# A change to a kernel

A Trainium2 kernel in raw Bass. Each change is traced through the code before it is run; then its result is given, and at the end why.

## The inputs

From the reference program:

~~~python
kernel_name = 'mk_gps_d1_gnn_r16_8e442d'
~~~

The reference program's inputs, by name, type and shape:

~~~text
x: float32 [3125, 256]
src: int32 [50000]
dst: int32 [50000]
edge_type_3: int32 [50000]
L0_gnn_conv_w: float32 [3, 3, 256, 256]
L0_gnn_gru_wih: float32 [3, 768, 256]
L0_gnn_gru_whh: float32 [3, 768, 256]
L0_gnn_gru_bih: float32 [3, 768]
L0_gnn_gru_bhh: float32 [3, 768]
L0_gnn_ln_gamma: float32 [256]
L0_gnn_ln_beta: float32 [256]
L0_mix_Wqkv: float32 [768, 256]
L0_mix_bqkv: float32 [768]
L0_mix_Wproj: float32 [256, 256]
L0_mix_bproj: float32 [256]
L0_mix_temperature: float32 [1, 8, 1, 1]
L0_ffn_Wg: float32 [256, 8]
L0_ffn_bg: float32 [8]
L0_ffn_W1: float32 [8, 256, 1024]
L0_ffn_b1: float32 [8, 1024]
L0_ffn_W2: float32 [8, 1024, 256]
L0_ffn_b2: float32 [8, 256]
~~~

## The kernel

This version passes the check below. Parts that the changes do not touch are left out, as marked.

~~~python
import concourse.bass as bass
from concourse import mybir
from contextlib import ExitStack
F32 = mybir.dt.float32
F16 = mybir.dt.float16
BF16 = mybir.dt.bfloat16
I16 = mybir.dt.int16
I32 = mybir.dt.int32
ALU = mybir.AluOpType
ACT = mybir.ActivationFunctionType
AX = mybir.AxisListType
N, C, E = 3125, 256, 50000
STEPS, TYPES = 3, 3
P = 128
KC = C // P
PT = 112
TILES = 28
NP = PT * TILES
GW = 4 * PT
GROUPS = NP // GW
LAST = N - PT * (TILES - 1)
# ... lines 22 to 39 left out
HEADS, HD = 8, 32
ND = HD // 2 + 1
FEAT = ND * HD + HD + 1
FCH = (FEAT + P - 1) // P
FP = FCH * P
VD = HD + 1
SC = float(HD) ** 0.25
# ... lines 47 to 50 left out
def counted(eng, sem, base):
    count = [0]
    def step(ins):
        count[0] += 1
        ins.then_inc(sem, 1)
        eng.wait_ge(sem, base + count[0])
        return count[0]
    return step
def scoped(nc, ctx):
    mine = []
    def sem(name):
        mine.append(nc.alloc_semaphore(name))
        return mine[-1]
# ... lines 64 to 69 left out
    def sb(name, shape, dt=F32):
        return nc.alloc_sbuf_tensor(name, shape, dt)
    sem = nc.alloc_semaphore
# ... lines 73 to 77 left out
    sums = nc.dram_tensor("h_sums", [NP, C], F32).ap()
# ... lines 79 to 82 left out
    ident = sb("ident", [P, P])
    ones = sb("ones", [1, 512])
# ... lines 85 to 96 left out
        def _(e):
            e.memset(ident[:, :], 0.0).then_inc(s_z, 1)
            e.wait_ge(s_z, 1)
            e.affine_select(out=ident[:, :], in_=ident[:, :], compare_op=ALU.not_equal, fill=1.0,
                            base=0, pattern=[[-1, P]], channel_multiplier=1).then_inc(s_c, 1)
            e.memset(ones[:, :], 1.0).then_inc(s_c, 1)
            e.iota(iota_d[:, :], [[1, DT]], base=0, channel_multiplier=0).then_inc(s_c, 1)
        @block.vector
        def _(e):
            e.wait_ge(s_c, 3)
            for t in range(TYPES):
                e.tensor_scalar(iota_keys[:, t * DT:(t + 1) * DT], iota_d[:, :], TYPEKEY * t, None, ALU.add).then_inc(cdve, 1)
            e.wait_ge(cdve, 3)
    edge_tables(nc, A, ones, keys, bases, idx0, idx1, tab)
    with nc.sbuf_tensor("acc_mix", [PT, TILES, C], F32) as acc:
        with nc.sbuf_tensor("xnT", [P, KC, NP], F32) as xnT:
# ... lines 113 to 119 left out
def edge_tables(nc, A, ones, keys, bases, idx0, idx1, tab):
    with ExitStack() as ctx:
        sem = scoped(nc, ctx)
        def sb(name, shape, dt=F32):
            return ctx.enter_context(nc.sbuf_tensor(name, shape, dt))
        def ps(name, shape):
            return ctx.enter_context(nc.psum_tensor(name, shape, F32))
# ... lines 127 to 133 left out
        low, high, span = (sb(f"e_{n}", [1, NB]) for n in ("low", "high", "span"))
# ... lines 135 to 143 left out
        with nc.Block() as block:
# ... lines 145 to 155 left out
            def _(e):
                e.memset(anti[:, :], 0.0).then_inc(e_io, 1)
                e.wait_ge(e_io, 1)
                e.affine_select(out=anti[:, :], in_=anti[:, :], compare_op=ALU.not_equal, fill=1.0,
                                base=1 - P, pattern=[[1, P]], channel_multiplier=1).then_inc(e_io, 1)
# ... lines 161 to 223 left out
def normalise(nc, tag, acc, xnT, ident, load=None, rows=None, cols=None, keep=None):
    with ExitStack() as ctx:
        sem = scoped(nc, ctx)
# ... lines 227 to 231 left out
        xr = ctx.enter_context(nc.sbuf_tensor(f"{tag}_xr", [PT, 2, C], F32))
        pt = [ctx.enter_context(nc.psum_tensor(f"{tag}_pt{i}", [P, KC, 256], F32)) for i in range(2)]
        n_z, n_in, n_d, n_v, n_s, n_x, n_t, n_c, n_o, n_g, n_l, n_b = (sem(f"norm_{tag}_{n}") for n in (
            "zeroed", "loaded", "dve", "var", "std", "rows", "turned", "copied", "stored", "high", "low", "stats"))
        with nc.Block() as block:
            @block.vector
            def _(e):
# ... lines 239 to 252 left out
                with e.Fori(0, TILES // 2) as pair:
                    i = pair * 2
                    for b in range(2):
# ... lines 256 to 261 left out
                        if rows is not None:
                            e.wait_ge(n_g, i + b + 1)
                            e.tensor_tensor(gm[:, bass.ds(i + b, 1), C:2 * C].rearrange("p a c -> p (a c)"), xr[:, b, :],
                                            gm[:, bass.ds(i + b, 1), 0:C].rearrange("p a c -> p (a c)"), ALU.subtract).then_inc(n_l, 1)
            @block.scalar
            def _(e):
                e.wait_ge(n_v, 1)
                e.activation(std[:, :], rstd[:, :], ACT.Sqrt).then_inc(n_s, 1)
                if keep is not None:
                    e.sem_inc(n_g, 2)
                with e.Fori(0, TILES // 2) as pair:
                    i = pair * 2
                    for b in range(2):
                        e.wait_ge(n_x, i + b + 1)
                        if rows is not None:
                            e.activation(gm[:, bass.ds(i + b, 1), 0:C].rearrange("p a c -> p (a c)"), xr[:, b, :], ACT.Copy).then_inc(n_g, 1)
                        if keep is not None:
                            e.activation(keep[:, bass.ds(i + b, 1), :].rearrange("p a c -> p (a c)"), xr[:, b, :], ACT.Copy).then_inc(n_g, 1)
                        e.wait_ge(n_t, i + b + 3)
                        e.activation(xnT[:, :, bass.ds((i + b) * PT, PT)], pt[b][:, :, 0:PT], ACT.Copy).then_inc(n_c, 1)
            @block.tensor
            def _(e):
                e.sem_inc(n_c, 2)
                e.sem_inc(n_t, 2)
                with e.Fori(0, TILES // 2) as pair:
                    i = pair * 2
                    for b in range(2):
                        e.wait_ge(n_x, i + b + 1)
                        e.wait_ge(n_c, i + b + 1)
                        for k in range(KC):
                            last = e.transpose(pt[b][:, k, 0:PT], xr[:, b, k * P:(k + 1) * P], ident[0:PT, 0:PT])
                        last.then_inc(n_t, 1)
            @block.sync
            def _(e):
                if load is not None:
# ... lines 297 to 299 left out
                    e.dma_start(acc[0:LAST, TILES - 1, :], load[n:N, :]).then_inc(n_in, 16)
                    e.wait_ge(n_l, TILES)
                    e.dma_start(rows.rearrange("(i p) c -> p i c", p=PT), gm[:, :, :]).then_inc(n_o, 16)
                    e.wait_ge(n_c, TILES + 2)
                    e.dma_start(cols, xnT[:, :, :]).then_inc(n_o, 16)
                    e.wait_ge(n_o, 32)
def mix(nc, A, acc, xnT, ident, ones):
    with ExitStack() as ctx:
        m_parts = ctx.enter_context(nc.sbuf_tensor("moments", [P, HEADS * FCH, 3, VD], BF16))
        qT = [ctx.enter_context(nc.sbuf_tensor(f"q_cols{i}", [P, KC, NP], F16)) for i in range(2)]
        mix_moments(nc, A, xnT, ident, ones, m_parts, qT)
        yo = ctx.enter_context(nc.sbuf_tensor("mix_y", [PT, TILES, C], F32))
        mix_queries(nc, ident, m_parts, qT, yo)
        mix_project(nc, A, acc, ident, ones, yo)
def mix_moments(nc, A, xnT, ident, ones, m_parts, qT):
    with ExitStack() as ctx:
        sem = scoped(nc, ctx)
        def sb(name, shape, dt=F32):
# ... lines 318 to 509 stand in the diff
                step(e.tensor_tensor(M[:, :, :], M[:, :, :], m_parts[:, :, 0, :], ALU.subtract))
                step(e.tensor_copy(m_parts[:, :, 1, :], M[:, :, :]))
                step(e.tensor_tensor(m_parts[:, :, 2, :], M[:, :, :], m_parts[:, :, 1, :], ALU.subtract))
def mix_queries(nc, ident, m_parts, qT, yo):
    with ExitStack() as ctx:
        sem = scoped(nc, ctx)
        def sb(name, shape, dt=F32):
            return ctx.enter_context(nc.sbuf_tensor(f"mq_{name}", shape, dt))
        def ps(name, shape):
            return ctx.enter_context(nc.psum_tensor(f"mq_{name}", shape, F32))
        HPC = P // HD
        wrap = sb("wrap", [P, HPC, HD + HD // 2])
        sel = sb("sel", [P, HPC, FP], F16)
        rep = sb("rep", [P, HPC, P], F16)
        ones_row = sb("ones_row", [1, GW], F16)
        one_rows = sb("one_rows", [1, P], F16)
        a = [sb(f"a{b}", [P, GW]) for b in range(2)]
        F = [sb(f"F{c}", [P, GW]) for c in range(FCH)]
        zero = sb("zero", [1, P], F16)
        zero_y = sb("zero_y", [1, 4 * 3 * VD], F16)
        Fh = [[sb(f"Fh{b}{c}", [P, GW], F16) for c in range(FCH)] for b in range(2)]
        Fl = [[sb(f"Fl{b}{c}", [P, GW], F16) for c in range(FCH)] for b in range(2)]
        yr = sb("yr", [PT, 4, 1])
        ysum = sb("ysum", [PT, 4, VD])
        pa = ps("pa", [P, GW])
        pb = [ps(f"pb{c}", [P, GW]) for c in range(FCH)]
        py = [ps(f"py{b}", [PT, 4, 3, VD]) for b in range(2)]
        S = {n: sem(f"mq_{n}") for n in ("set", "ready", "a", "a_out", "b", "feat", "f_hi", "f_lo", "f_lo_pool", "y", "recip", "y_out")}
        TURNS = GROUPS * HEADS
        ON_POOL = (0, 1, 3)
        ON_DVE = [c for c in range(FCH) if c not in ON_POOL]
        def rows(c):
            return 2 * HD if c == FCH - 1 else P
        def turns(body, lead):
            def run(e):
                if lead:
                    lead(e, 0, 0)
                with e.Fori(0, TURNS // 2 - 1) as p:
# ... lines 548 to 552 left out
        with nc.Block() as block:
            @block.vector
            def _(e):
# ... lines 556 to 561 left out
                win = bass.AP(wrap[:, :, :].tensor, wrap[:, :, :].offset, [list(w4[0]), [HD + HD // 2, HPC], [1, ND], [1, HD]])
# ... lines 563 to 575 left out
                e.sem_inc(S["f_lo"], len(ON_DVE))
                e.sem_inc(S["feat"], FCH + 1)
                e.sem_inc(S["y_out"], 2)
                def low(e, w, b, c):
                    e.wait_ge(S["f_hi"], w * FCH + c + 1 + FCH)
                    e.wait_ge(S["y"], w + 1)
                    e.tensor_tensor(Fl[b][c][0:rows(c), :], F[c][0:rows(c), :], Fh[b][c][0:rows(c), :], ALU.subtract).then_inc(S["f_lo"], 1)
                def features(e, w, b):
# ... lines 584 to 592 left out
                        e.tensor_tensor(F[c][0:rows(c), :], a[b][0:rows(c), :], pb[c][0:rows(c), :], ALU.mult).then_inc(S["feat"], 1)
# ... lines 594 to 611 left out
            def _(e):
                e.sem_inc(S["a_out"], 1)
                e.sem_inc(S["f_hi"], FCH)
                def high(e, w, b):
# ... lines 616 to 622 left out
                def body(e, w, b, more):
                    if more:
                        high(e, w + 1, 1 - b)
                turns(body, high)(e)
            @block.gpsimd
            def _(e):
                e.sem_inc(S["f_lo_pool"], len(ON_POOL))
                def low(e, w, b):
                    for c in ON_POOL:
                        e.wait_ge(S["f_hi"], w * FCH + c + 1 + FCH)
                        e.wait_ge(S["y"], w + 1)
                        e.tensor_tensor(Fl[b][c][0:rows(c), :], F[c][0:rows(c), :], Fh[b][c][0:rows(c), :], ALU.subtract).then_inc(S["f_lo_pool"], 1)
                def body(e, w, b, more):
                    if more:
                        low(e, w + 1, 1 - b)
                turns(body, low)(e)
            @block.tensor
            def _(e):
# ... lines 641 to 645 left out
                def factor(e, w, bank, s, o, last_chunk):
                    g, h = w // HEADS, w % HEADS
                    for i in range(2):
                        mm = e.matmul(bank[:, :], s[:, bass.ds(h % HPC, 1), o:o + P].rearrange("p a c -> p (a c)"),
                                      qT[i][:, bass.ds(h // HPC, 1), bass.ds(g * GW, GW)].rearrange("p a c -> p (a c)"),
                                      start=(i == 0), stop=(i == 1 and not last_chunk))
                    if last_chunk:
                        mm = e.matmul(bank[:, :], one_rows[:, :], ones_row[:, :], start=False, stop=True)
# ... lines 654 to 686 left out
def mix_project(nc, A, acc, ident, ones, yo):
    with ExitStack() as ctx:
        sem = scoped(nc, ctx)
        def sb(name, shape, dt=F32):
            return ctx.enter_context(nc.sbuf_tensor(f"mp_{name}", shape, dt))
        def ps(name, shape):
            return ctx.enter_context(nc.psum_tensor(f"mp_{name}", shape, F32))
# ... lines 694 to 699 left out
        S = {n: sem(f"mp_{n}") for n in ("in", "ys", "turned", "yT", "sum", "added")}
        PAIRS = TILES // 2
        def tiles(body):
            def run(e):
                with e.Fori(0, PAIRS - 1) as p:
                    for b in range(2):
                        body(e, p * 2 + b, b, True)
                body(e, TILES - 2, 0, True)
                body(e, TILES - 1, 1, False)
            return run
        with nc.Block() as block:
            @block.sync
            def _(e):
                e.dma_start(wp[:, :, :], A["WprojT"].rearrange("(k p) n -> p k n", p=P)).then_inc(S["in"], 16)
                e.dma_start(bp[:, :], A["L0_mix_bproj"].rearrange("(a n) -> a n", a=1)).then_inc(S["in"], 16)
# ... lines 715 to 719 left out
                def body(e, i, b, more):
                    if more:
                        turn(e, i + 1, 1 - b)
                    e.wait_ge(S["turned"], i + 3)
                    e.wait_ge(S["sum"], i + 1)
                    e.activation(yT[b][:, :, :], pt[b][:, :, :], ACT.Copy).then_inc(S["yT"], 1)
# ... lines 726 to 729 left out
                e.sem_inc(S["turned"], 2)
# ... lines 731 to 752 left out
                def body(e, i, b, more):
                    e.wait_ge(S["sum"], i + 3)
                    r = acc[:, bass.ds(i, 1), :].rearrange("p a c -> p (a c)")
                    e.tensor_tensor(r, r, po[b][:, :], ALU.add).then_inc(S["added"], 1)
# ... lines 757 to 759 left out
        sem = scoped(nc, ctx)
# ... lines 761 to 810 left out
        def sb(name, shape, dt=F32):
            return ctx.enter_context(nc.sbuf_tensor(f"g_{name}", shape, dt))
# ... lines 813 to 831 left out
        sem = scoped(nc, ctx)
        def sb(name, shape, dt=F32):
            return ctx.enter_context(nc.sbuf_tensor(f"g{s}_{name}", shape, dt))
        def ps(name, shape):
            return ctx.enter_context(nc.psum_tensor(f"g{s}_{name}", shape, F32))
        names = ("w_in", "b_in", "set", "onehot", "batch", "added", "tables", "paced", "cleared", "ended", "pr", "pz", "pi", "ph", "r", "z", "t1", "t2", "n", "d",
                 "dz", "hnew", "turn", "rows_hi", "rows_lo", "hsum", "row_store", "col_store", "base_in")
        S = {n: sem(f"g{s}_{n}") for n in names}
# ... lines 840 to 844 left out
        base = sb("base", [P, KC, GW]) if last_step else None
# ... lines 846 to 1077 left out
                    e.tensor_tensor(brz[:, :, :], bi[:, :, :], bh[:, :, :], ALU.add).then_inc(S["set"], 1)
                else:
                    e.sem_inc(S["set"], 1)
# ... lines 1081 to 1109 left out
        sem = scoped(nc, ctx)
        def sb(name, shape, dt=F32):
            return ctx.enter_context(nc.sbuf_tensor(f"go_{name}", shape, dt))
        gm = sb("sums", [PT, TILES, C])
# ... lines 1114 to 1124 left out
            def _(e):
                e.dma_start(gm[:, :, :], sums.rearrange("(i p) c -> p i c", p=PT)).then_inc(o_gm, 16)
                e.dma_start(gam[:, :], A["L0_gnn_ln_gamma"].rearrange("(a c) -> a c", a=1).to_broadcast([PT, C])).then_inc(o_in, 16)
                e.dma_start(bet[:, :], A["L0_gnn_ln_beta"].rearrange("(a c) -> a c", a=1).to_broadcast([PT, C])).then_inc(o_in, 16)
                e.dma_start(acc[:, :, :], acc_rows.rearrange("(i p) c -> p i c", p=PT)).then_inc(o_acc, 16)
            @block.scalar
            def _(e):
                e.wait_ge(o_v, 1)
                e.activation(std[:, :], rstd[:, :], ACT.Sqrt).then_inc(o_s, 1)
# ... lines 1134 to 1174 left out
        sem = scoped(nc, ctx)
        def sb(name, shape, dt=F32):
            return ctx.enter_context(nc.sbuf_tensor(f"fg_{name}", shape, dt))
        wg, bg = sb("wg", [P, KC, XPT]), sb("bg", [1, XPT])
        none = sb("none", [P, C])
        xs = [sb(f"xs{b}", [P, KC, PT]) for b in range(2)]
# ... lines 1181 to 1201 left out
            def _(e):
                e.iota(io_i[:, :], [[1, XPT]], base=0, channel_multiplier=0).then_inc(f_io, 1)
# ... lines 1204 to 1249 left out
        sem = scoped(nc, ctx)
        def sb(name, shape, dt=F32):
            return ctx.enter_context(nc.sbuf_tensor(f"fr_{name}", shape, dt))
        io_i, io = sb("io_i", [PT, XPT], I32), sb("io", [PT, XPT])
        before = sb("before", [PT, PT])
        column = sb("column", [PT, 1])
# ... lines 1256 to 1258 left out
        run = sb("run", [1, TILES + 1, XPT])
        count_i, count = sb("count_i", [1, XPT], I32), sb("count", [1, XPT])
        start = sb("start", [1, XPT + 1])
        base = sb("base", [1, XPT])
        offset = sb("offset", [1, TILES, XPT])
# ... lines 1264 to 1313 left out
            def _(e):
                e.wait_ge(r_taken, 1)
                flat = taken[:, :, :].rearrange("p t x -> p (t x)")
                e.matmul(pc[:, :], column[:, :], flat, start=True, stop=True).then_inc(r_count, 1)
                e.matmul(pr[:, :], before[:, :], flat, start=True, stop=False)
                e.wait_ge(r_off, 1)
                e.matmul(pr[:, :], ones[0:1, 0:PT], offset[:, :, :].rearrange("p t x -> p (t x)"), start=False, stop=True).then_inc(r_rank, 1)
def ffn_turn(nc, ident, slots_in, slotsT):
    with ExitStack() as ctx:
        sem = scoped(nc, ctx)
        PART = 8
        LOADS = SLOTS // P // PART
        xr = [ctx.enter_context(nc.sbuf_tensor(f"ft_x{b}", [P, PART, C], F32)) for b in range(2)]
        pt = [ctx.enter_context(nc.psum_tensor(f"ft_p{b}", [P, KC, 2 * P], F32)) for b in range(2)]
        loaded = [sem(f"ft_loaded{b}") for b in range(2)]
        turned, copied = sem("ft_turned"), sem("ft_copied")
        H = PART // 2
        with nc.Block() as block:
            @block.sync
            def _(e):
                with e.Fori(0, LOADS // 2) as pair:
                    for b in range(2):
                        n = pair * 2 + b
                        e.wait_ge(turned, n * H + H)
                        e.dma_start(xr[b][:, :, :], slots_in[bass.ds(n * PART * P, PART * P), :].rearrange("(a p) c -> p a c", p=P)).then_inc(loaded[b], 16)
            @block.tensor
            def _(e):
                e.sem_inc(turned, 2 * H)
                e.sem_inc(copied, 2)
                with e.Fori(0, LOADS // 2) as pair:
                    for b in range(2):
                        n = pair * 2 + b
                        e.wait_ge(loaded[b], pair * 16 + 16)
                        for q in range(H):
                            e.wait_ge(copied, n * H + q + 1)
                            for k in range(KC):
                                for a in range(2):
                                    mm = e.transpose(pt[q % 2][:, k, a * P:(a + 1) * P], xr[b][:, 2 * q + a, k * P:(k + 1) * P], ident[:, :])
                            mm.then_inc(turned, 1)
            @block.scalar
            def _(e):
                with e.Fori(0, LOADS) as n:
                    for q in range(H):
                        e.wait_ge(turned, n * H + q + 1 + 2 * H)
                        e.activation(slotsT[:, :, bass.ds(n * (PART * P) + q * 2 * P, 2 * P)], pt[q % 2][:, :, :], ACT.Copy).then_inc(copied, 1)
def ffn_experts(nc, A, slotsT, first_tile, slots_out):
    with ExitStack() as ctx:
        sem = scoped(nc, ctx)
        def sb(name, shape, dt=F32):
            return ctx.enter_context(nc.sbuf_tensor(f"f_{name}", shape, dt))
# ... lines 1364 to 1369 left out
        p1 = [ctx.enter_context(nc.psum_tensor(f"f_p1{i}", [P, ST], F32)) for i in range(4)]
        p2 = [ctx.enter_context(nc.psum_tensor(f"f_p2{i}", [P, C], F32)) for i in range(2)]
        x_in = [sem(f"ffn_weights{i}") for i in range(2)]
        x_st = [sem(f"ffn_stored{i}") for i in range(2)]
        x_b, x_p1, x_h, x_p2, x_y, x_done = (sem(f"ffn_{n}") for n in ("bias", "hidden_sum", "hidden", "expert_sum", "rows", "expert_done"))
        NFT = SLOTS // ST
        def tiles(e, x):
            t0 = e.value_load(first_tile[0:1, x:x + 1], min_val=0, max_val=NFT - 1)
            t1 = e.value_load(first_tile[0:1, x + 1:x + 2], min_val=1, max_val=NFT)
            return e.Fori(t0, t1)
        with nc.Block() as block:
# ... lines 1381 to 1398 left out
            def _(e):
# ... lines 1400 to 1402 left out
                for x in range(XPT):
                    e.wait_ge(x_in[x % 2], 32 * (x // 2 + 1))
                    with tiles(e, x) as t:
                        for m in range(HC):
                            e.wait_ge(x_h, t * HC + m + 1)
                            for k in range(KC):
                                mm = e.matmul(p1[m % 4][:, :], w1[:, x % 2, k, m * P:(m + 1) * P], slotsT[:, k, bass.ds(t * ST, ST)], start=(k == 0), stop=(k == KC - 1))
                            mm.then_inc(x_p1, 1)
                        e.wait_ge(x_h, (t + 1) * HC + 4)
                        for c in range(2):
                            e.wait_ge(x_y, t * 2 + c + 1)
                            for m in range(HC):
                                mm = e.matmul(p2[c][:, :], hid[:, m, c * P:(c + 1) * P], w2[:, x % 2, m, :], start=(m == 0), stop=(m == HC - 1))
# ... lines 1416 to 1428 left out
            def _(e):
# ... lines 1430 to 1432 left out
                for x in range(XPT):
                    with tiles(e, x) as t:
                        for c in range(2):
                            e.wait_ge(x_p2, t * 2 + c + 1 + 2)
                            e.wait_ge(x_st[c], t * 16 + 16)
                            e.tensor_tensor(ys[:, c, :], p2[c][:, :], b2[:, x, :], ALU.add).then_inc(x_y, 1)
# ... lines 1439 to 1442 left out
def ffn_combine(nc, acc, choice, pos, slots_out, out):
    with ExitStack() as ctx:
        sem = scoped(nc, ctx)
        RING = 8
        y = [ctx.enter_context(nc.sbuf_tensor(f"fc_y{r}", [PT, C], F32)) for r in range(RING)]
        used, c_o = sem("fc_used"), sem("fc_stored")
        landed = [nc.alloc_semaphore(f"fc_landed{r}") for r in range(RING)]
        with nc.Block() as block:
            @block.gpsimd
            def _(e):
                for n in range(2 * TILES):
                    if n >= RING:
                        e.wait_ge(used, n - RING + 1)
                    e.indirect_dma_start(y[n % RING][:, :], None, slots_out, bass.IndirectOffsetOnAxis(ap=pos[:, n % 2, n // 2:n // 2 + 1], axis=0)).then_inc(landed[n % RING], 16)
            @block.vector
            def _(e):
                for n in range(2 * TILES):
# ... lines 1460 to 1462 left out
                    e.scalar_tensor_tensor(out=acc[:, n // 2, :], in0=y[n % RING][:, :], scalar=choice[:, n // 2, 2 + n % 2:3 + n % 2],
                                           in1=acc[:, n // 2, :], op0=ALU.mult, op1=ALU.add).then_inc(used, 1)
            @block.sync
            def _(e):
# ... lines 1467 to 1471 left out
                e.dma_start(out[h * PT:n, :].rearrange("(i p) c -> p i c", p=PT), acc[:, h:TILES - 1, :]).then_inc(c_o, 16)
                e.dma_start(out[n:N, :], acc[0:LAST, TILES - 1, :]).then_inc(c_o, 16)
                e.wait_ge(c_o, 48)
def kernel(**inputs):
    import numpy as _np
    import concourse.bacc as _bacc
    from concourse import mybir as _mybir
    from concourse.bass_utils import run_bass_kernel_spmd as _run
    i = {k: _np.asarray(v) for k, v in inputs.items()}
    laid = {n: i[n] for n in ("x", "src", "dst", "edge_type_3", "L0_gnn_ln_gamma", "L0_gnn_ln_beta", "L0_mix_bqkv",
                              "L0_mix_bproj", "L0_mix_temperature", "L0_ffn_Wg", "L0_ffn_bg", "L0_ffn_W1",
                              "L0_ffn_W2", "L0_ffn_b2")}
    laid["convT"] = i["L0_gnn_conv_w"].transpose(0, 1, 3, 2)
    laid["wihT"] = i["L0_gnn_gru_wih"].transpose(0, 2, 1)
    laid["whhT"] = i["L0_gnn_gru_whh"].transpose(0, 2, 1)
# ... lines 1487 to 1492 stand in the diff
    arrays, A = {}, {}
    for name, a in laid.items():
        a = _np.ascontiguousarray(a)
        arrays[f"in_{name}"] = a
        A[name] = nc.dram_tensor(f"in_{name}", a.shape, _mybir.dt.from_np(a.dtype), kind="ExternalInput").ap()
    A["out"] = nc.dram_tensor("out_0", (3125, 256), F32, kind="ExternalOutput").ap()
    gps_layer_kernel(nc, A)
    r = _run(nc, [arrays], core_ids=[0])
    return r.results[0]["out_0"]
~~~

## The check

Each version is built for the chip and then run in the instruction-level simulator with its race detector on. The run must end, and the outputs must be finite and agree with the reference within bounds. A version can fail by a data race, a semaphore race, a deadlock, NaN or inf, wrong values, a read of memory that it has not written, or a refusal by the build. The simulator fills memory that was never written with NaN and refuses most reads of bytes that still belong to an earlier tile. The race detector takes semaphore waits and drains, with what follows from them, as order. Queue order serves between TensorE's matmuls and transposes, except in the row-tile case below; on another engine it does not order a compute instruction's write after an earlier compute instruction's read, whatever the distance. It also counts as data races, when nothing orders them, two engines on one PSUM bank and 32-partition quadrant, reads included; two matmuls from different row tiles of one tiling mode into one bank and quadrant; and two Pool instructions in which different Q7 cores both read or both write the same 16 partitions, the cores being counted from each operand's start partition. A wait on an engine's compute instruction covers its earlier compute instructions. Most reads of SBUF or PSUM bytes last written under another tensor's name are refused, padding included.

## Change 1, to the kernel above

~~~diff
--- before.py
+++ after.py
@@ -318,192 +318,274 @@
             return ctx.enter_context(nc.sbuf_tensor(f"mk_{name}", shape, dt))
         def ps(name, shape):
             return ctx.enter_context(nc.psum_tensor(f"mk_{name}", shape, F32))
+        NF = ND * HD + HD
+        NW = NF + 1
+        HH = HEADS // 2
         w = sb("w", [P, KC, 3 * C])
-        wb = sb("wb", [1, 3 * C])
+        bq = sb("bq", [P, KC])
+        bkv = sb("bkv", [3, 2 * C])
+        part = [sb(f"part{i}", [3, 2 * C], BF16) for i in range(3)]
+        left = sb("left", [3, 2 * C])
+        three = sb("three", [3, 2 * C])
+        bias3 = sb("bias3", [3, 2 * C], BF16)
+        ones3 = sb("ones3", [3, PT], BF16)
+        block_sum = sb("block_sum", [P, P // HD])
+        block_ones = sb("block_ones", [P, P // HD, HD])
         temp = sb("temp", [P, HEADS])
         tsq = sb("tsq", [P, HEADS])
         factor = sb("factor", [P, HEADS, FCH])
         M = sb("M", [P, HEADS * FCH, VD])
-        mask = sb("mask", [PT, TILES])
-        xs = [sb(f"xs{b}", [P, KC, PT]) for b in range(2)]
-        sq = sb("sq", [PT, 2 * C])
-        ss = sb("ss", [PT, 3, 2 * HEADS])
-        one = sb("one", [PT, HEADS])
-        ext = sb("ext", [PT, HEADS, HD + HD // 2])
-        qn = sb("qn", [PT, C])
-        F = sb("F", [PT, HEADS, ND * HD + HD])
-        Fh, Fl = ([sb(f"F{n}{b}", [PT, HEADS, FP], F16) for b in range(2)] for n in "hl")
-        vf, vr = sb("vf", [PT, HEADS, VD]), sb("vr", [PT, HEADS, VD])
-        v = [[sb(f"v{b}{i}", [PT, HEADS, VD], BF16) for i in range(3)] for b in range(2)]
-        zero = sb("zero", [P, 15 * VD])
-        pqk = [ps(f"pqk{b}", [PT, 2 * C]) for b in range(2)]
-        pv = [ps(f"pv{b}", [PT, C]) for b in range(2)]
-        pm = [ps(f"pm{i}", [P, 15 * VD]) for i in range(3)]
-        pqt = ps("pqt", [P, KC, PT])
-        S = {n: sem(f"mk_{n}") for n in ("in", "set", "vset", "dve", "pool", "xs", "proj", "pfree", "sq", "ss", "sqrt", "qn", "qt",
-                                         "q_hi", "q_lo", "feat", "f_hi", "f_lo", "f_lo_pool", "vf", "v_parts", "mm", "out")}
-        NF = ND * HD + HD
-        H2 = HEADS // 2
-        PAIRS = TILES // 2
-        def tiles(body):
-            def run(e):
-                with e.Fori(0, PAIRS - 1) as p:
-                    for b in range(2):
-                        body(e, p * 2 + b, b, True)
-                body(e, TILES - 2, 0, True)
-                body(e, TILES - 1, 1, False)
-            return run
-        def ext_window():
-            a = ext[:, :, :].ap
-            return bass.AP(ext[:, :, :].tensor, ext[:, :, :].offset, [list(a[0]), [HD + HD // 2, HEADS], [1, ND], [1, HD]])
+        mask = sb("mask", [PT, 1])
+        one = sb("one", [PT, HEADS, 1])
+        qc = [sb(f"qc{b}", [P, GW]) for b in range(2)]
+        qs = [sb(f"qs{b}", [P, GW]) for b in range(2)]
+        qr = [sb(f"qr{b}", [P, GW]) for b in range(2)]
+        qn = [sb(f"qn{b}", [P, GW]) for b in range(2)]
+        sq = [sb(f"sq{b}", [PT, C]) for b in range(2)]
+        ss = [sb(f"ss{b}", [PT, 3, HEADS]) for b in range(2)]
+        ext = [sb(f"ext{b}", [PT, HEADS, HD + HD // 2]) for b in range(2)]
+        F = [sb(f"F{b}", [PT, HEADS, NW]) for b in range(2)]
+        vf = [sb(f"vf{b}", [PT, HEADS, VD]) for b in range(2)]
+        sums = sb("sums", [P, 5 * 512])
+        pm = [ps(f"pm{i}", [P, 512]) for i in range(5)]
+        pkv = [ps(f"pkv{b}", [PT, 2 * C]) for b in range(2)]
+        S = {n: sem(f"mk_{n}") for n in ("in", "zero", "mask", "set", "biased", "q_sum", "q_out", "q_norm", "q_root", "q_dve", "q_new", "q_hi", "q_lo",
+                                         "kv", "sq", "v", "ss", "root", "small", "ext", "wrap", "linear", "feat", "mm", "sums", "turned", "out")}
+        QT = GROUPS * KC
+        def column(h, f):
+            return (h // 2) * NW + f
+        def pieces(h):
+            a, b = column(h, 0), column(h, NW)
+            cut = (a // 512 + 1) * 512
+            return ((a, cut), (cut, b))
         with nc.Block() as block:
             @block.sync
             def _(e):
                 e.dma_start(w[:, :, :], A["WqkvT"].rearrange("(k p) n -> p k n", p=P)).then_inc(S["in"], 16)
-                e.dma_start(wb[:, :], A["L0_mix_bqkv"].rearrange("(a n) -> a n", a=1)).then_inc(S["in"], 16)
+                e.dma_start(bq[:, :], A["bqT"]).then_inc(S["in"], 16)
+                e.dma_start(bkv[:, :], A["L0_mix_bqkv"][C:3 * C].rearrange("(a n) -> a n", a=1).to_broadcast([3, 2 * C])).then_inc(S["in"], 16)
                 e.dma_start(temp[:, :], A["L0_mix_temperature"].rearrange("a h b c -> (a b c) h").to_broadcast([P, HEADS])).then_inc(S["in"], 16)
             @block.gpsimd
             def _(e):
-                e.memset(mask[:, :], 1.0 / N).then_inc(S["set"], 1)
+                e.memset(mask[:, :], 1.0 / N).then_inc(S["zero"], 1)
+                e.wait_ge(S["zero"], 1)
+                e.affine_select(out=mask[:, :], in_=mask[:, :], compare_op=ALU.is_ge, fill=0.0, base=LAST - 1,
+                                pattern=[[0, 1]], channel_multiplier=-1).then_inc(S["mask"], 1)
+            @block.tensor
+            def _(e):
+                def project(i):
+                    if i >= 2:
+                        e.wait_ge(S["sq"], i - 1)
+                        e.wait_ge(S["v"], i - 1)
+                        e.wait_ge(S["ext"], i - 1)
+                    for k in range(KC):
+                        e.matmul(pkv[i % 2][:, :], xnT[:, k, i * PT:(i + 1) * PT], w[:, k, C:3 * C], start=(k == 0), stop=False)
+                    e.matmul(pkv[i % 2][:, :], ones3[:, :], bias3[:, :], start=False, stop=True).then_inc(S["kv"], 1)
+                def query(n):
+                    g, m = n // KC, n % KC
+                    if n >= 2:
+                        e.wait_ge(S["q_out"], 2 * (n - 1))
+                    for k in range(KC):
+                        mm = e.matmul(pm[n % 2][:, 0:GW], w[:, k, m * P:(m + 1) * P], xnT[:, k, g * GW:(g + 1) * GW], start=(k == 0), stop=(k == KC - 1))
+                    mm.then_inc(S["q_sum"], 1)
+                def norm(n):
+                    e.wait_ge(S["q_out"], 2 * (n + 1))
+                    if n >= 2:
+                        e.wait_ge(S["q_root"], n - 1)
+                    e.matmul(pm[2 + n % 2][:, 0:GW], block_ones[:, :, :].rearrange("p a b -> p (a b)"), qs[n % 2][:, :], start=True, stop=True).then_inc(S["q_norm"], 1)
+                e.wait_ge(S["in"], 16 * 4)
                 e.wait_ge(S["set"], 1)
-                m = mask[:, TILES - 1:TILES]
-                e.affine_select(out=m, in_=m, compare_op=ALU.is_ge, fill=0.0, base=LAST - 1,
-                                pattern=[[0, 1]], channel_multiplier=-1).then_inc(S["set"], 1)
-                e.sem_inc(S["v_parts"], 1)
-                e.wait_ge(S["vset"], 1)
-                none = zero[0:PT, 0:HEADS * VD].rearrange("p (h e) -> p h e", h=HEADS)
-                e.sem_inc(S["f_lo_pool"], 1)
-                def body(e, i, b, more):
-                    n = 3 * i
-                    e.wait_ge(S["vf"], i + 1)
-                    e.wait_ge(S["mm"], i + 1)
-                    e.tensor_tensor(v[b][0][:, :, :], vf[:, :, :], none, ALU.subtract).then_inc(S["pool"], 1)
-                    e.wait_ge(S["pool"], n + 1)
-                    e.tensor_tensor(vr[:, :, :], vf[:, :, :], v[b][0][:, :, :], ALU.subtract).then_inc(S["pool"], 1)
-                    e.wait_ge(S["pool"], n + 2)
-                    e.tensor_tensor(v[b][1][:, :, :], vr[:, :, :], none, ALU.subtract).then_inc(S["pool"], 1)
-                    e.wait_ge(S["pool"], n + 3)
-                    e.tensor_tensor(v[b][2][:, :, :], vr[:, :, :], v[b][1][:, :, :], ALU.subtract).then_inc(S["v_parts"], 1)
-                    e.wait_ge(S["f_hi"], 2 * i + 2)
-                    e.tensor_tensor(Fl[b][:, H2:HEADS, 0:NF], F[:, H2:HEADS, :], Fh[b][:, H2:HEADS, 0:NF], ALU.subtract).then_inc(S["f_lo_pool"], 1)
-                tiles(body)(e)
+                for n in range(QT):
+                    query(n)
+                    if n:
+                        norm(n - 1)
+                norm(QT - 1)
+                e.wait_ge(S["biased"], 1)
+                project(0)
+                project(1)
+                e.wait_ge(S["q_root"], QT)
+                for i in range(TILES):
+                    e.wait_ge(S["v"], i + 1)
+                    e.wait_ge(S["linear"], i + 1)
+                    e.wait_ge(S["feat"], i + 1)
+                    for h in range(0, HEADS, 2):
+                        for half in range(2):
+                            for d in range(2):
+                                a, b = pieces(h + d)[half]
+                                f = a - column(h + d, 0)
+                                mm = e.matmul(pm[a // 512][64 * d:64 * d + VD, a % 512:a % 512 + b - a], vf[i % 2][:, h + d, :], F[i % 2][:, h + d, f:f + b - a],
+                                              start=(i == 0 and a % 512 == 0), stop=(i == TILES - 1), skip_group_check=True)
+                    mm.then_inc(S["mm"], 1)
+                    if i + 2 < TILES:
+                        project(i + 2)
+                e.wait_ge(S["sums"], 10)
+                for m in range(3):
+                    for j in range(min(15, HEADS * FCH - 15 * m)):
+                        h, c = (15 * m + j) // FCH, (15 * m + j) % FCH
+                        r = 64 * (h % 2)
+                        o = column(h, c * P)
+                        mm = e.matmul(pm[m][:, j * VD:(j + 1) * VD], sums[r:r + VD, o:o + P], ident[r:r + VD, r:r + VD], start=(j == 0), stop=True, skip_group_check=True)
+                    mm.then_inc(S["turned"], 1)
             @block.scalar
             def _(e):
-                def load_x(e, i, b):
-                    e.wait_ge(S["proj"], i + 1)
-                    e.activation(xs[b][:, :, :], xnT[:, :, bass.ds(i * PT, PT)], ACT.Copy).then_inc(S["xs"], 1)
-                def body(e, i, b, more):
-                    e.wait_ge(S["proj"], i + 3)
-                    e.activation(sq[:, :], pqk[b][:, :], ACT.Square).then_inc(S["sq"], 1)
+                def query(n):
+                    m = n % KC
+                    e.wait_ge(S["q_sum"], n + 1)
+                    if n >= 2:
+                        e.wait_ge(S["q_norm"], n - 1)
+                        e.wait_ge(S["q_new"], n - 1)
+                    e.activation(qs[n % 2][:, :], pm[n % 2][:, 0:GW], ACT.Square, bias=bq[:, m:m + 1]).then_inc(S["q_out"], 1)
+                    e.activation(qc[n % 2][:, :], pm[n % 2][:, 0:GW], ACT.Identity, bias=bq[:, m:m + 1]).then_inc(S["q_out"], 1)
+                def root(n):
+                    e.wait_ge(S["q_norm"], n + 1)
+                    if n >= 2:
+                        e.wait_ge(S["q_new"], n - 1)
+                    e.activation(qr[n % 2][:, :], pm[2 + n % 2][:, 0:GW], ACT.Sqrt, scale=1.0 / (16 * SC * SC)).then_inc(S["q_root"], 1)
+                def high(n):
+                    g, m = n // KC, n % KC
+                    e.wait_ge(S["q_new"], n + 1)
+                    e.activation(qT[0][:, m, g * GW:(g + 1) * GW], qn[n % 2][:, :], ACT.Copy).then_inc(S["q_hi"], 1)
+                def spread(i):
+                    e.wait_ge(S["kv"], i + 1)
+                    if i >= 2:
+                        e.wait_ge(S["ss"], i - 1)
+                        e.wait_ge(S["mm"], i - 1)
+                    e.activation(sq[i % 2][:, :], pkv[i % 2][:, 0:C], ACT.Square).then_inc(S["sq"], 1)
+                    v = pkv[i % 2][:, C:2 * C].rearrange("p (h d) -> p h d", h=HEADS)
+                    if i < TILES - 1:
+                        e.activation(vf[i % 2][:, :, 1:VD], v, ACT.Copy, scale=1.0 / N).then_inc(S["v"], 1)
+                    else:
+                        e.wait_ge(S["mask"], 1)
+                        e.activation(vf[i % 2][:, :, 1:VD], v, ACT.Identity, scale=mask[:, 0:1])
+                        e.activation(vf[i % 2][:, :, 0:1], one[:, :, :], ACT.Identity, scale=mask[:, 0:1]).then_inc(S["v"], 1)
+                def scale(i):
                     e.wait_ge(S["ss"], i + 1)
-                    e.activation(ss[:, 1, :], ss[:, 0, :], ACT.Sqrt).then_inc(S["sqrt"], 1)
-                    if more:
-                        load_x(e, i + 1, 1 - b)
-                    e.wait_ge(S["mm"], i + 1)
-                    for half in range(2):
-                        e.wait_ge(S["feat"], 2 * i + half + 1)
-                        hs = slice(half * H2, (half + 1) * H2)
-                        e.activation(Fh[b][:, hs, 0:NF], F[:, hs, :], ACT.Copy).then_inc(S["f_hi"], 1)
-                    e.wait_ge(S["qt"], i + 2)
-                    e.activation(qT[0][:, :, bass.ds(i * PT, PT)], pqt[:, :, :], ACT.Copy).then_inc(S["q_hi"], 1)
-                load_x(e, 0, 0)
-                tiles(body)(e)
-            @block.tensor
-            def _(e):
-                e.sem_inc(S["proj"], 2)
-                e.sem_inc(S["qt"], 1)
-                e.sem_inc(S["mm"], 2)
-                e.wait_ge(S["in"], 16 * 3)
-                e.wait_ge(S["vset"], 1)
-                for m in range(3):
-                    e.matmul(pm[m][:, :], zero[:, 0:P], zero[:, :], start=True, stop=False, skip_group_check=True)
-                def project(e, i, b):
-                    e.wait_ge(S["xs"], i + 1)
-                    e.wait_ge(S["pfree"], i + 1)
-                    for o, bank, n in ((0, pqk[b], 2 * C), (2 * C, pv[b], C)):
-                        for k in range(KC):
-                            e.matmul(bank[:, :], xs[b][:, k, :], w[:, k, o:o + n], start=(k == 0), stop=False)
-                        mm = e.matmul(bank[:, :], ones[0:1, 0:PT], wb[:, o:o + n], start=False, stop=True)
-                    mm.then_inc(S["proj"], 1)
-                def body(e, i, b, more):
-                    e.wait_ge(S["qn"], i + 1)
-                    e.wait_ge(S["q_lo"], i + 1)
-                    for k in range(KC):
-                        mm = e.transpose(pqt[:, k, :], qn[:, k * P:(k + 1) * P], ident[0:PT, 0:PT])
-                    mm.then_inc(S["qt"], 1)
-                    if more:
-                        project(e, i + 1, 1 - b)
-                    e.wait_ge(S["f_lo"], i + 1)
-                    e.wait_ge(S["f_lo_pool"], i + 2)
-                    e.wait_ge(S["v_parts"], i + 2)
-                    for u in range(HEADS * FCH):
-                        h, c, j = u // FCH, u % FCH, u % 15
-                        for f, parts in ((Fh[b], v[b]), (Fl[b], v[b][0:2])):
-                            for part in parts:
-                                mm = e.matmul(pm[u // 15][:, j * VD:(j + 1) * VD], f[:, h, c * P:(c + 1) * P], part[:, h, :],
-                                              start=False, stop=False, skip_group_check=True)
-                    mm.then_inc(S["mm"], 1)
-                project(e, 0, 0)
-                tiles(body)(e)
+                    e.activation(ss[i % 2][:, 1, :], ss[i % 2][:, 0, :], ACT.Sqrt, scale=1.0 / (16 * SC * SC)).then_inc(S["root"], 1)
+                def copies(i):
+                    e.wait_ge(S["ext"], i + 1)
+                    e.activation(ext[i % 2][:, :, HD:HD + HD // 2], ext[i % 2][:, :, 0:HD // 2], ACT.Copy).then_inc(S["wrap"], 1)
+                    e.activation(F[i % 2][:, :, ND * HD:NF], ext[i % 2][:, :, 0:HD], ACT.Copy).then_inc(S["linear"], 1)
+                e.wait_ge(S["in"], 16 * 4)
+                e.wait_ge(S["set"], 1)
+                for n in range(QT + 2):
+                    if n < QT:
+                        query(n)
+                    if 0 < n <= QT:
+                        root(n - 1)
+                    if n > 1:
+                        high(n - 2)
+                spread(0)
+                scale(0)
+                for i in range(TILES):
+                    if i + 1 < TILES:
+                        spread(i + 1)
+                    copies(i)
+                    if i + 1 < TILES:
+                        scale(i + 1)
+                for m in range(5):
+                    e.wait_ge(S["mm"], TILES)
+                    e.activation(sums[0:VD, m * 512:(m + 1) * 512], pm[m][0:VD, :], ACT.Copy).then_inc(S["sums"], 1)
             @block.vector
             def _(e):
-                step = counted(e, S["vset"], 0)
-                step(e.memset(zero[:, :], 0.0))
-                step(e.memset(one[:, :], 1.0))
-                for f in Fh + Fl:
-                    step(e.memset(f[:, :, NF:FP], 0.0))
-                for f in Fh:
-                    step(e.memset(f[:, :, NF:NF + 1], 1.0))
-                e.wait_ge(S["in"], 16 * 3)
+                step = counted(e, S["small"], 0)
+                for hh in range(P // HD):
+                    step(e.tensor_reduce(block_sum[:, hh:hh + 1], ident[:, hh * HD:(hh + 1) * HD], AX.X, ALU.add))
+                step(e.tensor_copy(block_ones[:, :, :], block_sum[:, :].unsqueeze(2).to_broadcast([P, P // HD, HD])))
+                e.sem_inc(S["set"], 1)
+                e.memset(sums[:, :], 0.0)
+                e.memset(one[:, :, :], 1.0)
+                e.memset(ones3[:, :], 1.0)
+                for b in range(2):
+                    e.memset(vf[b][:, :, 0:1], 1.0 / N)
+                    e.memset(F[b][:, :, NF:NW], 1.0)
+                e.wait_ge(S["in"], 16 * 4)
+                step(e.tensor_copy(part[0][:, :], bkv[:, :]))
+                step(e.tensor_tensor(left[:, :], bkv[:, :], part[0][:, :], ALU.subtract))
+                step(e.tensor_copy(part[1][:, :], left[:, :]))
+                step(e.tensor_tensor(left[:, :], left[:, :], part[1][:, :], ALU.subtract))
+                step(e.tensor_copy(part[2][:, :], left[:, :]))
+                step(e.tensor_scalar(three[:, :], part[0][:, :], ident[0:3, 0:1], None, ALU.mult))
+                step(e.scalar_tensor_tensor(out=three[:, :], in0=part[1][:, :], scalar=ident[0:3, 1:2], in1=three[:, :], op0=ALU.mult, op1=ALU.add))
+                step(e.scalar_tensor_tensor(out=bias3[:, :], in0=part[2][:, :], scalar=ident[0:3, 2:3], in1=three[:, :], op0=ALU.mult, op1=ALU.add))
+                e.sem_inc(S["biased"], 1)
                 step(e.tensor_tensor(tsq[:, :], temp[:, :], temp[:, :], ALU.mult))
                 step(e.tensor_scalar(factor[:, :, :], tsq[:, :].unsqueeze(2).to_broadcast([P, HEADS, FCH]), 1.0 / 16, None, ALU.mult))
                 for c in (0, FCH - 1):
                     step(e.tensor_scalar(factor[0:HD, :, c], factor[0:HD, :, c], 0.5, None, ALU.mult))
                 step(e.tensor_scalar(factor[HD:2 * HD, :, FCH - 1], temp[HD:2 * HD, :], SC ** 2, None, ALU.mult))
-                step(e.memset(factor[2 * HD:3 * HD, :, FCH - 1], 16 * SC ** 4))
-                e.wait_ge(S["set"], 2)
-                e.sem_inc(S["pfree"], 2)
-                e.sem_inc(S["q_lo"], 1)
-                KS = 7
-                def body(e, i, b, more):
-                    step = counted(e, S["dve"], KS * i)
+                step(e.memset(factor[2 * HD:P, :, FCH - 1], 0.0))
+                step(e.memset(factor[2 * HD:2 * HD + 1, :, FCH - 1], 16 * SC ** 4))
+                def query(n):
+                    g, m = n // KC, n % KC
+                    q = counted(e, S["q_dve"], 2 * n)
+                    e.wait_ge(S["q_root"], n + 1)
+                    q(e.tensor_scalar(qr[n % 2][:, :], qr[n % 2][:, :], 1e-12 / (4 * SC * SC), None, ALU.max))
+                    q(e.reciprocal(qr[n % 2][:, :], qr[n % 2][:, :]))
+                    if n >= 2:
+                        e.wait_ge(S["q_hi"], n - 1)
+                        e.wait_ge(S["q_lo"], n - 1)
+                    e.wait_ge(S["q_out"], 2 * (n + 1))
+                    e.tensor_tensor(qn[n % 2][:, :], qc[n % 2][:, :], qr[n % 2][:, :], ALU.mult).then_inc(S["q_new"], 1)
+                def low(n):
+                    g, m = n // KC, n % KC
+                    e.wait_ge(S["q_hi"], n + 1)
+                    e.tensor_tensor(qT[1][:, m, g * GW:(g + 1) * GW], qn[n % 2][:, :], qT[0][:, m, g * GW:(g + 1) * GW], ALU.subtract).then_inc(S["q_lo"], 1)
+                def squares(i):
                     e.wait_ge(S["sq"], i + 1)
-                    e.tensor_reduce(ss[:, 0, :], sq[:, :].rearrange("p (h d) -> p h d", h=2 * HEADS), AX.X, ALU.add).then_inc(S["ss"], 1)
-                    e.wait_ge(S["v_parts"], i + 1)
-                    e.tensor_scalar(vf[:, :, 1:VD], pv[b][:, :].rearrange("p (h d) -> p h d", h=HEADS), mask[:, bass.ds(i, 1)], None, ALU.mult)
-                    e.tensor_scalar(vf[:, :, 0:1], one[:, :].unsqueeze(2), mask[:, bass.ds(i, 1)], None, ALU.mult).then_inc(S["vf"], 1)
-                    e.wait_ge(S["sqrt"], i + 1)
-                    step(e.tensor_scalar(ss[:, 2, 0:HEADS], ss[:, 1, 0:HEADS], SC, 1e-12, ALU.mult, ALU.max))
-                    step(e.tensor_scalar(ss[:, 2, HEADS:2 * HEADS], ss[:, 1, HEADS:2 * HEADS], 1e-12, None, ALU.max))
-                    step(e.reciprocal(ss[:, 2, :], ss[:, 2, :]))
-                    step(e.tensor_scalar(ss[:, 2, 0:HEADS], ss[:, 2, 0:HEADS], 4 * SC * SC, None, ALU.mult))
-                    step(e.tensor_scalar(ss[:, 2, HEADS:2 * HEADS], ss[:, 2, HEADS:2 * HEADS], 4 * SC, None, ALU.mult))
-                    e.wait_ge(S["qt"], i + 1)
-                    e.tensor_tensor(qn[:, :].rearrange("p (h d) -> p h d", h=HEADS), pqk[b][:, 0:C].rearrange("p (h d) -> p h d", h=HEADS),
-                                    ss[:, 2, 0:HEADS].unsqueeze(2).to_broadcast([PT, HEADS, HD]), ALU.mult).then_inc(S["qn"], 1)
-                    step(e.tensor_tensor(ext[:, :, 0:HD], pqk[b][:, C:2 * C].rearrange("p (h d) -> p h d", h=HEADS),
-                                         ss[:, 2, HEADS:2 * HEADS].unsqueeze(2).to_broadcast([PT, HEADS, HD]), ALU.mult))
-                    e.sem_inc(S["pfree"], 1)
-                    step(e.tensor_copy(ext[:, :, HD:HD + HD // 2], ext[:, :, 0:HD // 2]))
-                    win = ext_window()
-                    for half in range(2):
-                        if half:
-                            e.wait_ge(S["f_lo_pool"], i + 1)
-                        hs = slice(half * H2, (half + 1) * H2)
-                        e.tensor_copy(F[:, hs, ND * HD:NF], ext[:, hs, 0:HD])
-                        for h in range(half * H2, (half + 1) * H2):
-                            ins = e.tensor_tensor(F[:, h, 0:ND * HD].rearrange("p (d j) -> p d j", d=ND),
-                                                  ext[:, h, 0:HD].unsqueeze(1).to_broadcast([PT, ND, HD]), win[:, h, :, :], ALU.mult)
+                    if i >= 2:
+                        e.wait_ge(S["ext"], i - 1)
+                    e.tensor_reduce(ss[i % 2][:, 0, :], sq[i % 2][:, :].rearrange("p (h d) -> p h d", h=HEADS), AX.X, ALU.add).then_inc(S["ss"], 1)
+                def inverse(i):
+                    r = counted(e, S["out"], 2 * i)
+                    e.wait_ge(S["root"], i + 1)
+                    r(e.tensor_scalar(ss[i % 2][:, 2, :], ss[i % 2][:, 1, :], 1e-12 / (4 * SC), None, ALU.max))
+                    r(e.reciprocal(ss[i % 2][:, 2, :], ss[i % 2][:, 2, :]))
+                def extend(i):
+                    if i >= 2:
+                        e.wait_ge(S["feat"], i - 1)
+                        e.wait_ge(S["linear"], i - 1)
+                    e.wait_ge(S["kv"], i + 1)
+                    e.tensor_tensor(ext[i % 2][:, :, 0:HD], pkv[i % 2][:, 0:C].rearrange("p (h d) -> p h d", h=HEADS),
+                                    ss[i % 2][:, 2, :].unsqueeze(2).to_broadcast([PT, HEADS, HD]), ALU.mult).then_inc(S["ext"], 1)
+                def features(i, h):
+                    x = ext[i % 2]
+                    a = x[:, :, :].ap
+                    W = HD + HD // 2
+                    turned = bass.AP(x[:, :, :].tensor, x[:, h:h + 1, :].offset, [list(a[0]), [W, 2], [1, ND], [1, HD]])
+                    if h == 0:
+                        e.wait_ge(S["wrap"], i + 1)
+                        if i >= 2:
+                            e.wait_ge(S["mm"], i - 1)
+                    ins = e.tensor_tensor(F[i % 2][:, h:h + 2, 0:ND * HD].rearrange("p h (d j) -> p h d j", d=ND),
+                                          x[:, h:h + 2, 0:HD].unsqueeze(2).to_broadcast([PT, 2, ND, HD]), turned, ALU.mult)
+                    if h == HEADS - 2:
                         ins.then_inc(S["feat"], 1)
-                    e.wait_ge(S["f_hi"], 2 * i + 1)
-                    e.tensor_tensor(Fl[b][:, 0:H2, 0:NF], F[:, 0:H2, :], Fh[b][:, 0:H2, 0:NF], ALU.subtract).then_inc(S["f_lo"], 1)
-                    e.wait_ge(S["q_hi"], i + 1)
-                    e.tensor_tensor(qT[1][:, :, bass.ds(i * PT, PT)], pqt[:, :, :], qT[0][:, :, bass.ds(i * PT, PT)], ALU.subtract).then_inc(S["q_lo"], 1)
-                tiles(body)(e)
-                e.wait_ge(S["mm"], TILES + 2)
-                step = counted(e, S["out"], 0)
+                for n in range(QT + 1):
+                    if n < QT:
+                        query(n)
+                    if n:
+                        low(n - 1)
+                squares(0)
+                inverse(0)
+                extend(0)
+                for i in range(TILES):
+                    if i + 1 < TILES:
+                        squares(i + 1)
+                    features(i, 0)
+                    features(i, 2)
+                    if i + 1 < TILES:
+                        inverse(i + 1)
+                    features(i, 4)
+                    if i + 1 < TILES:
+                        extend(i + 1)
+                    features(i, 6)
+                for m in range(5):
+                    e.wait_ge(S["mm"], TILES)
+                    e.tensor_copy(sums[64:64 + VD, m * 512:(m + 1) * 512], pm[m][64:64 + VD, :]).then_inc(S["sums"], 1)
+                step = counted(e, S["out"], 2 * TILES)
                 for m in range(3):
                     n = min(15, HEADS * FCH - 15 * m)
+                    e.wait_ge(S["turned"], m + 1)
                     step(e.tensor_copy(M[:, 15 * m:15 * m + n, :], pm[m][:, 0:n * VD].rearrange("p (u e) -> p u e", e=VD)))
                 step(e.tensor_tensor(M[:, :, :], M[:, :, :], factor[:, :, :].rearrange("p h c -> p (h c)").unsqueeze(2).to_broadcast([P, HEADS * FCH, VD]), ALU.mult))
                 step(e.tensor_copy(m_parts[:, :, 0, :], M[:, :, :]))
@@ -1487,6 +1569,7 @@
     laid["bihT"] = i["L0_gnn_gru_bih"].reshape(3, 6, 128).transpose(2, 0, 1)
     laid["bhhT"] = i["L0_gnn_gru_bhh"].reshape(3, 6, 128).transpose(2, 0, 1)
     laid["WqkvT"] = i["L0_mix_Wqkv"].T
+    laid["bqT"] = i["L0_mix_bqkv"][0:256].reshape(2, 128).T
     laid["WprojT"] = i["L0_mix_Wproj"].T
     laid["b1T"] = i["L0_ffn_b1"].reshape(8, 8, 128).transpose(2, 0, 1)
     nc = _bacc.Bacc("TRN2", target_bir_lowering=False, num_devices=1)
~~~

### Trace

1. The diff, hunk by hunk.
 - Allocations: `w`, `bq`, `bkv`, bias splits, `block_ones`, paired `qc/qs/qr/qn`, `sq/ss/ext/F/vf`, `sums [P, 2560]`. PSUM has `pm0..4` of `[P, 512]` and `pkv0..1`.
 - `column` and `pieces` lay four head pairs at 577 columns each over five banks.
 - sync: four loads, so "in" reaches 64. gpsimd: `mask`.
 - tensor: query projection and norm in `pm[0..3]`, k/v in `pkv`, moments in `pm[0..4]`, then turning matmuls into `pm[0..2]`.
 - scalar: squares, roots, copies, `sums[0:VD]`. vector: bias split, factor, query, features, `sums[64:64+VD]`, `M`.
 - host: `bqT`, (128, 2), matching `bq [P, KC]`.

2. Space. PSUM is 7 banks of 2 KiB. In SBUF, `F` in fp32 takes 2*8*577*4 = 36,928 bytes. The removed `F`, `Fh`, `Fl` took 18,432 + 40,960, against `sums` at 10,240 and queries at 14,336. Growth is small.

3. Bias. `part[0..2]` split `bkv` on three equal rows; multiplying by columns 0, 1, 2 of `ident[0:3]` leaves piece r on row r. Each op is stepped. `ones3` is set before these steps, and "biased" rises after their waits, so `e.wait_ge(S["biased"], 1)` covers `ones3` and `bias3`.

4. Query ring, QT = 14. Does the triangle of tensor, scalar and vector stall? n=0: scalar gives q_out 2; tensor runs query 1, then norm 0 (q_norm 1); scalar query 1, root 0; vector query 0 gives q_new 1. n=2: scalar needs q_norm >= 1 and q_new >= 1, both met; then root 1 and high 0. Vector query 2 needs q_hi >= 1 and q_lo >= 1, and low(0) ran just before. Last: root(13) needs q_norm 14 from `norm(QT - 1)`; high(13) runs at n=15 and low(13) at n=14. No cycle. Reuse of `pm[n % 2]` waits for q_out 2(n-1), both readers of n-2.

5. Can ScalarE and VectorE meet on a `pkv` bank? `spread(i)` reads it twice, `extend(i)` once. `inverse(i)` waits "root" i+1, and `scale(i)` follows `spread(i)` on scalar, so a wait on it covers the earlier reads. `extend(i)` comes after it. `project(i + 2)` waits "sq", "v" and "ext" at i+1. Ordered.

6. Feature loop. i=0: wrap 1, then features, feat 1, linear 1, moments, mm 1. i=2: `spread(2)` waits ss 1 and mm 1 before it writes `vf[0]`; `features(2, 0)` waits mm >= 1 before overwriting `F[0]`; `copies(2)` follows `spread(2)`'s mm wait. `extend(2)` waits feat 1 and linear 1. i=27: `mask` is waited for, and column 0 of `vf[1]` is rewritten before "v". `one` was set before the stepped vector ops that precede q_new, on which scalar has waited. The memsets of `vf` column 0 and `F[:, :, NF:NW]` are covered likewise. "out" counts 2 per tile to 56, then starts from `2 * TILES`.

7. Moment columns. `pieces` gives (0,512),(512,577); (577,1024),(1024,1154); (1154,1536),(1536,1731); (1731,2048),(2048,2308). Each stays in one bank. The first piece of each bank has a%512 == 0 and start at i=0. The PSUM page of the Trainium skill says that start clears the bank's bits for the written quadrants: 33 rows at 0 cover quadrants 0 and 1, and at 64 quadrants 2 and 3. So (577,1024) finds clear bits and overwrites. Sound for data written.

8. What is written in `pm[4]`? The only pieces with a//512 == 4 are (2048,2308), which is columns 0..259. Queries use `pm[n % 2]` and norms `pm[2 + n % 2]`, hence banks 0..3. The turning matmuls use m = 0..2. No matmul or memset writes `pm[4]` columns 260..511. The removed block had `e.matmul(pm[m][:, :], zero[:, 0:P], zero[:, :], start=True, ...)`, which gave every element of its banks a value; nothing replaces it.

9. What reads `pm[4]`? `e.activation(sums[0:VD, m * 512:(m + 1) * 512], pm[m][0:VD, :], ACT.Copy)` with m=4 reads columns 0..511 on partitions 0..32, 252 of them unwritten. The vector twin reads `pm[m][64:64 + VD, :]` the same way. Start clears only the bits, never data, so it cannot count as initialisation. Either the bytes were never written (NaN) or they hold an earlier tensor's data from `edge_tables` or `normalise`. Does anything shield it? `e.memset(sums[:, :], 0.0)` only fills the destination, which the copy overwrites. The read is certain on every schedule.

10. Are those columns used? For h=6, c=4, `o` = 1731+512 = 2243 and the slice ends at 2371, so columns 2308..2370 enter the turning matmul, on partitions 65..127 of its output. The zero in `factor` would not remove a NaN. Bank 3 is full: (1536,1731) and (1731,2048). Banks 0..2 are full too.

11. The two `sums` copies of one bank run on different engines, on quadrants 0-1 and 2-3, so no collision.

12. The turning matmuls. Operands are `sums[r:r + VD, ...]` and `ident[r:r + VD, ...]` with r = 0 or 64: 33 rows, hence 64-row tiles at row 0 and row 64. In `pm[0]`, j=0..4 is head 0 (r=0) and j=5..9 is head 1 (r=64), all writing 128 partitions with no wait between. The same skill page says that TensorE writes from different row tiles of one mode into one bank and quadrant collide. That is a second fault, a PSUM race, but it sits after `e.wait_ge(S["sums"], 10)`, which needs the copies of step 9.

13. Ranking. The full-width copy of `pm[4]` is met before any turning matmul is issued, so the unwritten read comes first. If that read were let through, the row-tile race or NaN in `M` would follow. The forecast is a refused read of memory not written under this tensor's name.

Verdict before the run: it reads memory that it has not written, or goes out of bounds (chance of passing: 4 in 100).

### Result

The version read memory that it had not written, or went out of bounds.

~~~text
RuntimeError: Attempt to read data for psum tensor mk_pm4 (id: 13) accessed memory that's potentially conflicting with
  - el1 (line 126, 
~~~

## Trying a fix

Steps 8 and 9 found this fault: `mk_pm4` is the fifth bank, and `el1` (line 126, the `ps` of `edge_tables`) last owned some bytes of its unwritten columns; the message is cut there. Both copies need 260 columns. Step 12's row-tile race needs separate banks per row tile.

~~~diff
--- before.py
+++ after.py
@@ -420,7 +420,7 @@
                         project(i + 2)
                 e.wait_ge(S["sums"], 10)
-                for m in range(3):
-                    for j in range(min(15, HEADS * FCH - 15 * m)):
-                        h, c = (15 * m + j) // FCH, (15 * m + j) % FCH
+                for m in range(4):
+                    for j in range(2 * FCH):
+                        h, c = 4 * (m // 2) + m % 2 + 2 * (j // FCH), j % FCH
                         r = 64 * (h % 2)
                         o = column(h, c * P)
@@ -485,5 +485,6 @@
                 for m in range(5):
                     e.wait_ge(S["mm"], TILES)
-                    e.activation(sums[0:VD, m * 512:(m + 1) * 512], pm[m][0:VD, :], ACT.Copy).then_inc(S["sums"], 1)
+                    n = min(512, column(HEADS, 0) - m * 512)
+                    e.activation(sums[0:VD, m * 512:m * 512 + n], pm[m][0:VD, 0:n], ACT.Copy).then_inc(S["sums"], 1)
             @block.vector
             def _(e):
@@ -582,10 +583,11 @@
                 for m in range(5):
                     e.wait_ge(S["mm"], TILES)
-                    e.tensor_copy(sums[64:64 + VD, m * 512:(m + 1) * 512], pm[m][64:64 + VD, :]).then_inc(S["sums"], 1)
+                    n = min(512, column(HEADS, 0) - m * 512)
+                    e.tensor_copy(sums[64:64 + VD, m * 512:m * 512 + n], pm[m][64:64 + VD, 0:n]).then_inc(S["sums"], 1)
                 step = counted(e, S["out"], 2 * TILES)
-                for m in range(3):
-                    n = min(15, HEADS * FCH - 15 * m)
-                    e.wait_ge(S["turned"], m + 1)
-                    step(e.tensor_copy(M[:, 15 * m:15 * m + n, :], pm[m][:, 0:n * VD].rearrange("p (u e) -> p u e", e=VD)))
+                e.wait_ge(S["turned"], 4)
+                for h in range(HEADS):
+                    m, j = 2 * (h // 4) + h % 2, h // 2 % 2 * FCH
+                    step(e.tensor_copy(M[:, h * FCH:(h + 1) * FCH, :], pm[m][:, j * VD:(j + FCH) * VD].rearrange("p (u e) -> p u e", e=VD)))
                 step(e.tensor_tensor(M[:, :, :], M[:, :, :], factor[:, :, :].rearrange("p h c -> p (h c)").unsqueeze(2).to_broadcast([P, HEADS * FCH, VD]), ALU.mult))
                 step(e.tensor_copy(m_parts[:, :, 0, :], M[:, :, :]))
~~~

The last copies now stop at column 2308, and the memset of `sums` supplies zeros up to 2370. Banks `pm[0]` and `pm[2]` take even heads from row 0, `pm[1]` and `pm[3]` odd heads from row 64, ten units of 33 columns each. The new risk is the head order in `M` and the count of four on "turned"; both match by arithmetic. A later fault that the early stop hid, or a shortage of accuracy, remains possible. Chance of passing: 80 in 100.

The patched version passed the check.

The run confirms that the bounded copies and the regrouped turning matmuls pass together; the patched version was not run on a chip. The patch cures the fault. The hunk against the row-tile race was not tested alone. The cause's "needs separate banks per row tile" is too strong: semaphore waits at each switch of row tile would also order the writes. One wait for 4 gives up copying one turned bank into `M` while later banks are turned.

## Why change 1 failed

The rule comes from the check: most reads of bytes last written under another tensor's name are refused. A matmul's start clears bits, not data, so it writes nothing in the columns that its output leaves out.

Before the change the zero matmul wrote every column of each `pm` tensor, and the copies into `M` read only `pm[m][:, 0:n * VD]`, within those columns.

On a chip, the stale values reach only partitions 65..127 of the last chunk of heads 6 and 7. There `e.memset(factor[2 * HD:P, :, FCH - 1], 0.0)` leaves zero factors, so finite leftovers vanish and a NaN or inf bit pattern would survive. Which one the bank held is not run.

The trace in hindsight. The forecast was right, and steps 8 and 9 decided it. A slip stands in step 8, "gave every element of its banks a value": the removed zero matmul covered `15 * VD` = 495 of 512 fp32 columns in each of three banks. It filled those tensors, not their banks. The result settles only part of step 9's "either": some of the bytes still belonged to another tensor.

Step 12's second fault was not run. It is real by the PSUM page of the Trainium skill, since matmuls with operands at rows 0 and 64 wrote the same quadrants of one bank with no wait between them. The patched version lacks it: each of its four banks takes turning matmuls from a single row tile.

To carry over. When a change drops a fill or widens a copy, compare what each tensor's own writes cover with what every read of it takes. Where results are packed end to end across PSUM banks, the last bank may be only partly written. When operands of one bank's matmuls start at different partitions, check for different row tiles that write one quadrant with no wait between them.
